# A change to a kernel

A Trainium2 kernel in raw Bass. Each change is traced through the code before it is run; then its result is given, and at the end why.

## The inputs

From the reference program:

~~~python
kernel_name = 'mk_seq_postln_d1_jaxref_r4_88f30e'
~~~

The reference program's inputs, by name, type and shape:

~~~text
L0_attn_x: float32 [16, 512, 256]
L0_attn_qkv_w: float32 [768, 256]
L0_attn_proj_w: float32 [256, 256]
L0_attn_proj_b: float32 [256]
L0_attn_slopes: float32 [16]
L0_ffn_routing_W: float32 [8, 256]
L0_ffn_expert_bias: float32 [8]
L0_ffn_sW1: float32 [256, 128]
L0_ffn_sb1: float32 [128]
L0_ffn_sW2: float32 [128, 256]
L0_ffn_sb2: float32 [256]
L0_ffn_rW1: float32 [8, 256, 128]
L0_ffn_rb1: float32 [8, 128]
L0_ffn_rW2: float32 [8, 128, 256]
L0_ffn_rb2: float32 [8, 256]
~~~

## The kernel

This version passes the check below. Parts that the changes do not touch are left out, as marked.

~~~python
from contextlib import ExitStack
import numpy as np
import concourse.bass as bass
from concourse import mybir
ALU = mybir.AluOpType
ACT = mybir.ActivationFunctionType
# ... lines 7 to 30 stand in the diff
    def get(self, k):
        return None if k < 0 else self[k]
class Queues:
    def __init__(self, nc, ctx):
# ... lines 35 to 48 stand in the diff
        for waits, fn, sem, inc in self.todo[engine]:
            for name, value in waits:
                if passed.get(name, 0) < value:
                    eng.wait_ge(self.sems[name], value)
                    passed[name] = value
            if fn is None:
                continue
            ins = fn(eng)
            if sem is not None:
                ins.then_inc(self.sems[sem], inc)
def build(nc, A, out):
    with ExitStack() as ctx:
        _build(nc, ctx, A, out)
def _build(nc, ctx, A, out):
    def sb(name, shape, dt=F32):
        return ctx.enter_context(nc.sbuf_tensor(name, shape, dt))
    def ps(name, shape, dt=F32):
        return ctx.enter_context(nc.psum_tensor(name, shape, dt))
# ... lines 67 to 83 stand in the diff
    ka = [sb(f"ka{i}", [128, 8, T], BF16) for i in range(3)]
    ee = sb("ee", [128, 3, 4, T])
    vv = [sb(f"vv{i}", [128, 4, H, 32]) for i in range(2)]
# ... lines 87 to 93 stand in the diff
    ebb = sb("ebb", [128, 4, E])
    sb2 = sb("sb2", [128, C])
    rb2 = sb("rb2", [E, C])
# ... lines 97 to 103 stand in the diff
    mB = sb("mB", [128, H, 128], F16)
    sl = sb("sl", [128, H])
    slp = sb("slp", [128, 2, H])
    slq = sb("slq", [128, 2, H], F16)
    negm = sb("negm", [128, 2, 4, 4])
# ... lines 109 to 121 stand in the diff
    rs = sb("rs", [128, 2, 4])
    half = sb("half", [128, 2, 32])
    rr = sb("rr", [128, 12, 4, E])
    rm = sb("rm", [128, 4, 4])
    wkey = sb("wkey", [128, 4, E])
    cT = sb("cT", [E, T])
    th = sb("th", [128, T])
    cf = sb("cf", [128, 2, T])
    zb = sb("zb", [128, T])
# ... lines 131 to 133 left out
    pV = ps("pV", [128, T])
    pG = ps("pG", [128, T])
    pD = [ps(f"pD{i}", [128, 2, C]) for i in range(2)]
    d_part = [dr(f"d_part{i}", [2, 3, H, D, T], BF16) for i in range(2)]
    d_bias = dr("d_bias", [2, 3, 3, H, T], BF16)
    d_m = dr("d_m", [2, 4, 4, 2, 4, 32], BF16)
    d_sum = [dr(f"d_sum{i}", [4, T], F32) for i in range(2)]
    d_comb = dr("d_comb", [E, T], F32)
# ... lines 142 to 145 left out
    def load_x(b, *w):
        return dma(z[:, :, :], A["x"][b].rearrange("(t p) c -> p t c", p=128), *w, s="l_x")
    xT_in = load_xT(0)
    dma(rope[:, 0, :], A["k_cos"], s="l_rope")
    l_rope = dma(rope[:, 1, :], A["k_sin"], s="l_rope")
    dma(sl[:, :], A["slopes"].rearrange("(a h) -> a h", a=1).broadcast_to([128, H]), s="l_sl", by="scalar")
    l_sl = dma(tri[:, :, :], A["k_tri"], s="l_sl", by="scalar")
    pos = ee[:, 0, 0, 0:384]
    hot = ee[:, 0, 1, 0:H]
    slc = sb("slc", [128, 1])
    dma(hot, A["k_hot"], s="l_pos", by="scalar")
    l_pos = dma(pos, A["k_pos"], s="l_pos", by="scalar")
    l_ind = []
    for i in range(3):
        for t_, n_, r_ in ((qa[i][96:105, :, :], "k_qind", 9), (ka[i][105:116, :, :], "k_kind", 11)):
            l_ind.append(dma(t_, A[n_].rearrange("r (a t) -> r a t", a=1).broadcast_to([r_, 8, T]),
                             s="l_ind", by="scalar"))
    l_id = None
# ... lines 164 to 170 stand in the diff
    dma(sb2[:, :], A["sb2"].rearrange("(a c) -> a c", a=1).broadcast_to([128, C]), s="l_w")
    for t in range(4):
        dma(ebb[:, t, :], A["eb"].rearrange("(a c) -> a c", a=1).broadcast_to([128, E]), s="l_w")
# ... lines 174 to 194 stand in the diff
    g1 = link(lambda e: e.tensor_copy(pb[:, 0, 0:384], pv_), g0)
    g2 = link(lambda e: e.tensor_tensor(pv_, pv_, pb[:, 0, 0:384], ALU.subtract), g1)
    g3 = link(lambda e: e.tensor_copy(pb[:, 1, 0:384], pv_), g2)
# ... lines 198 to 208 stand in the diff
            s=f"qk_in{k_ % 3}")
        return dma(qa[k_ % 3][105:114, :, :], d_bias[1].rearrange("r p h t -> (r p) h t")[:, hs_, :], b_w, *w,
                   s=f"qk_in{k_ % 3}")
# ... lines 212 to 226 stand in the diff
            t = pe(lambda e, c=c: e.matmul(pG[:, :], wqkv[:, c, col:col + 128], xT[:, c, :], start=(c == 0),
                                           stop=(c == 1)),
                   l_qkv, xT_in_of[b], g_free[0], s="s_g" if c else None)
        i = last["n"] % 2
# ... lines 231 to 269 stand in the diff
        bias_rows(unit, free)
        hs_ = slice((unit % 2) * 8, (unit % 2) * 8 + 8)
        for side in range(2):
            dst = (qa, ka)[side][unit % 3]
            for n, p in enumerate((QPART, KPART)[side]):
# ... lines 275 to 280 stand in the diff
                yield 427
                tk = pe(lambda e, c=c, t=t: e.matmul(pG[:, t * C:(t + 1) * C],
                                                     xT[:, c, (2 * j + t) * 128:(2 * j + t + 1) * 128],
                                                     wqkv[:, c, 512:768], start=(c == 0), stop=(c == 1)),
                        xT_in_of[b], g_free[0], s="s_g" if (t and c) else None)
        r = act(lambda e: e.copy(vv[b % 2][:, 2 * j:2 * j + 2, :, 0:16],
                                 pG[:, :].rearrange("p (k h d) -> p k h d", k=2, h=H)),
                tk, pv_done.get(4 * (b - 2) + 3), ones, s="s_v")
        g_free[0] = r
        v_ready[b] = r
        xT_read(b, tk)
    xT_left = [6] * NB
    def xT_read(b, tk):
        xT_left[b] -= 1
        if xT_left[b] == 0 and b + 1 < NB:
            xT_in_of[b + 1] = load_xT(b + 1, tk)
    xT_in_of = Done({0: xT_in})
    qk_in, part_in = Done(), Done()
    pv_done = Done()
    xr_in = Done({0: x_in})
    s_max, s_exp, s_ev = Done(), Done(), Done()
    m_in = Done()
    def s_tile(s):
        b, h, t = s // 64, (s // 4) % 16, s % 4
        unit, hu = s // 32, h % 8
        bank = pS[s % 2]
        qs = slice(t * 128, t * 128 + 128)
        pe(lambda e: e.matmul(bank[:, :], qa[unit % 3][0:114, hu, qs], ka[unit % 3][0:114, hu, :], start=True, stop=False),
           qk_in[unit], l_ind[-1], s_max.get(s - 2))
        tk = pe(lambda e: e.matmul(bank[:, qs], tri[:, 1, :], mB[:, h, :], start=False, stop=True), s_const,
                s="s_s")
        g, j = s // 16, (s // 4) % 4
        s_max[s] = dve(lambda e: e.tensor_reduce(negm[:, g % 2, j, t:t + 1], bank[:, :], AX, ALU.max, negate=True),
                       tk, m_split.get(g - 2), s="s_max", cost=640)
        if s % 16 == 15:
            later(lambda: m_rows(g))
    m_split, m_turned, m_out = Done(), Done(), Done()
    def m_rows(g):
        i = g % 2
        a = dve(lambda e: e.tensor_copy(mp[:, i, :, 0, :], negm[:, i, :, :]), s_max[16 * g + 15],
                m_turned.get(g - 2), s="s_mp")
        a = m_split[g] = dve(lambda e: e.tensor_tensor(mp[:, i, :, 1, :], negm[:, i, :, :], mp[:, i, :, 0, :],
                                                       ALU.subtract), a, s="s_mp")
        a = m_turned[g] = dve(lambda e: e.transpose(mT[:, i, :], mp[:, i, :, :, :].rearrange("p h a t -> p (h a t)")),
# ... lines 325 to 331 stand in the diff
        for j in range(4):
            m_in[g] = dma(qa[u % 3][114:116, h0 + j, :].rearrange("p (t a i) -> p t a i", t=4, a=4),
                          d_m[i][:, j].rearrange("a p t i -> p t a i"), w, st_done.get(u - 3), s=f"m_in{i}")
    def st_tile(u):
        g, kt, hh = u // 16, (u % 16) // 4, u % 4
        b, h = g // 4, (g % 4) * 4 + hh
        unit, hu = u // 32, h % 8
# ... lines 339 to 345 stand in the diff
        if u % 32 == 31:
            st_done[unit] = tk
        w = u // 4
        s_exp[u] = act(lambda e: e.activation(ee[:, w % 3, hh, :], bank[:, :], ACT.Exp, scale=0.25), tk,
                       pv_quad.get(w - 3), g4, *(quick_done if u < 12 else ()), s="s_exp")
    pv_quad = Done()
    rec_done = Done()
    att_done = Done()
    def pv_step(w):
        g, kt = w // 4, w % 4
        b = g // 4
        for hh in range(4):
            h = (g % 4) * 4 + hh
            tk = pe(lambda e, hh=hh, h=h: e.matmul(pV[32 * hh:32 * hh + 32, :], vv[b % 2][:, kt, h, :],
                                                   ee[:, w % 3, hh, :], start=(kt == 0), stop=(kt == 3)),
                    s_exp[4 * w + 3], v_ready[b], s_ev.get(g - 1), s="s_pv" if hh == 3 else None)
# ... lines 362 to 398 stand in the diff
        for t in range(2):
# ... lines 400 to 406 stand in the diff
        if j == 1:
# ... lines 408 to 417 stand in the diff
                           cost=640)
        g_free[0] = z_in[b, j]
        for t in (2 * j, 2 * j + 1):
            stats[b, 0, t] = dve(lambda e, t=t: e.bn_stats(st[:, 0, t, :], z[:, t, :]), z_in[b, j], s="s_st", cost=350)
    stats = Done()
    def rstd(b, k):
        a = None
        for t in range(4):
            a = dve(lambda e, t=t: e.bn_aggr(mv[:, k, t, :], st[:, k, t, :]), stats[b, k, t], s="s_st", cost=350)
        a = link(lambda e: e.tensor_scalar(ve[:, k, :], mv[:, k, :, 1], EPS, None, ALU.add), a)
        return pool(lambda e: e.tensor_tensor(rs[:, k, :], ve[:, k, :], half[:, 0, 0:4], ALU.pow), a, s_half,
# ... lines 429 to 452 stand in the diff
            for t in range(4):
# ... lines 454 to 479 stand in the diff
        g_free[0] = a
        a = link(lambda e: e.tensor_scalar(R(1), R(0), -1.0, None, ALU.mult), a)
# ... lines 482 to 487 stand in the diff
    def RB(i):
        return rm[:, i, :].rearrange("p (t a) -> p t a", a=1).broadcast_to([128, 4, E])
    route_u, cp_read, route_a, route_c = Done(), Done(), Done(), Done()
    def route_softplus(b):
        todo = [lambda e: e.tensor_scalar(R(1), R(3), 2.0, None, ALU.add),
                lambda e: e.reciprocal(R(2), R(1)),
                lambda e: e.tensor_tensor(R(4), R(3), R(2), ALU.mult),
                lambda e: e.tensor_tensor(R(5), R(4), R(4), ALU.mult),
                lambda e: e.tensor_scalar(R(6), R(5), 1.0 / 17, None, ALU.mult)]
        todo += [lambda e, n=n: e.scalar_tensor_tensor(R(6), R(6), 1.0 / n, R(5), ALU.add, ALU.mult)
                 for n in (15, 13, 11, 9, 7, 5, 3)]
        todo += [lambda e: e.scalar_tensor_tensor(R(6), R(6), 1.0, R(4), ALU.add, ALU.mult),
                 lambda e: e.tensor_scalar(R(1), R(0), 0.0, None, ALU.max),
                 lambda e: e.scalar_tensor_tensor(R(6), R(6), 2.0, R(1), ALU.mult, ALU.add)]
# ... lines 502 to 509 stand in the diff
            a = link(fn, a)
        if todo[LINKS:]:
            later(lambda: chain(todo[LINKS:], a, done))
        else:
            done(a)
    def route_top2(b):
        todo = []
        for n, src in ((0, 7), (1, 11)):
            todo += [lambda e, src=src: e.tensor_reduce(rm[:, 0, :], R(src), AX, ALU.max),
                     lambda e, src=src: e.tensor_tensor(R(1), R(src), RB(0), ALU.is_equal),
                     lambda e: e.tensor_tensor(R(2), R(1), wkey[:, :, :], ALU.mult),
                     lambda e: e.tensor_reduce(rm[:, 1, :], R(2), AX, ALU.max),
                     lambda e, n=n: e.tensor_tensor(R(8 + n), R(2), RB(1), ALU.is_equal)]
            if n == 0:
                todo.append(lambda e: e.scalar_tensor_tensor(R(11), R(8), -1e30, R(7), ALU.mult, ALU.add))
        todo += [lambda e: e.tensor_tensor(R(10), R(8), R(9), ALU.add),
# ... lines 526 to 532 stand in the diff
        for t in range(4):
            yield 178
            tk = pe(lambda e, t=t: e.transpose(pG[0:E, t * 128:t * 128 + 128], R(10)[:, t, :], idf[:, :]),
                    route_c[b], g_free[0], s="s_g" if t == 3 else None)
        cp_read[b] = tk
# ... lines 538 to 567 stand in the diff
        n = 9 * b + e_
        h_ = hs[n % 2]
        if e_ == 0:
            a = dve(lambda e: e.tensor_scalar(h_[:, :], zb[:, :], 0.5, None, ALU.mult), a, down.get(n - 2),
                    s="s_a", cost=350)
        else:
            a = dve(lambda e: e.tensor_tensor(h_[:, :], zb[:, :], cf[:, e_ % 2, :], ALU.mult), a, cf_in[n],
                    down.get(n - 2), s="s_a", cost=600)
        a_done[n] = a
        if 0 < e_ < 7:
            later(lambda: cf_load(b, e_ + 2, comb_w[b]))
        hs_in[n] = dve(lambda e: e.scalar_tensor_tensor(h_[:, :], th[:, :], 1.0, h_[:, :], ALU.add, ALU.mult),
                       a, r, s="s_hs", cost=620)
    z2_in = Done()
    def down_job(b, e_):
        n = 9 * b + e_
        for t in range(4):
            yield 427
            tk = pe(lambda e, t=t: e.matmul(pD[t // 2][:, t % 2, :], hs[n % 2][:, t * 128:t * 128 + 128],
                                            w2[:, e_, :], start=(e_ == 0 and t % 2 == 0), stop=False,
                                            skip_group_check=True),
                    hs_in[n], z2_in.get(b - 1), s="s_d" if t == 3 else None)
        down[n] = tk
        if e_ == 8:
            for t in range(4):
                yield 427
                tk = pe(lambda e, t=t: e.matmul(pD[t // 2][:, t % 2, :], cT[:, t * 128:t * 128 + 128], rb2[:, :],
# ... lines 595 to 612 stand in the diff
        for t in range(4):
# ... lines 614 to 720 stand in the diff
    def _(e):
        q.run("sync", e)
    @block.tensor
# ... lines 724 to 758 left out
def kernel(**inputs):
# ... lines 760 to 768 left out
    w1 = np.concatenate([i["L0_ffn_sW1"][None], i["L0_ffn_rW1"]])
# ... lines 770 to 772 left out
    rw = np.zeros((128, 2, 32), np.float32)
# ... lines 774 to 789 left out
~~~

## The check

Each version is built for the chip and then run in the instruction-level simulator with its race detector on. The run must end, and the outputs must be finite and agree with the reference within bounds. A version can fail by a data race, a semaphore race, a deadlock, NaN or inf, wrong values, a read of memory that it has not written, or a refusal by the build. The simulator fills memory that was never written with NaN and refuses most reads of bytes that still belong to an earlier tile. The race detector takes semaphore waits and drains, with what follows from them, as order. Queue order serves between TensorE's matmuls and transposes, except in the row-tile case below; on another engine it does not order a compute instruction's write after an earlier compute instruction's read, whatever the distance. It also counts as data races, when nothing orders them, two engines on one PSUM bank and 32-partition quadrant, reads included; two matmuls from different row tiles of one tiling mode into one bank and quadrant; and two Pool instructions in which different Q7 cores both read or both write the same 16 partitions, the cores being counted from each operand's start partition. A wait on an engine's compute instruction covers its earlier compute instructions. Most reads of SBUF or PSUM bytes last written under another tensor's name are refused, padding included.

## Change 1, to the kernel above

~~~diff
--- before.py
+++ after.py
@@ -7,24 +7,25 @@
 F32 = mybir.dt.float32
 BF16 = mybir.dt.bfloat16
 F16 = mybir.dt.float16
+F32R = mybir.dt.float32r
 AX = mybir.AxisListType.X
 NB, T, C = 16, 512, 256
 H, D = 16, 16
 E = 8
-LAG = 28
+LAG = 27
 PVLAG = 6
 NTILE = NB * 64
 ROWS = 116
 EPS = 1e-5
-RATE = 1250
-STEP = 1600
-QK_GAP = 8000
-URGENT = 16
-LINKS = 6
-TOP = 6
-DOWN = 2.5
-QK_AT = -8
-V_AT = 44
+RATE = 1500
+URGENT = 24
+AHEAD = 2021
+SLACK = 180
+LINKS = 4
+SHARE = 1300
+QK_AT = -7
+V_AT = 46
+LATENCY = 253
 QPART = (0, 0, 1, 1, 0, 2)
 KPART = (0, 1, 0, 1, 2, 0)
 class Done(dict):
@@ -35,14 +36,25 @@
         self.nc, self.ctx = nc, ctx
         self.sems, self.count = {}, {}
         self.todo = {e: [] for e in ("tensor", "vector", "scalar", "gpsimd", "sync")}
-    def put(self, engine, fn, waits=(), sem=None, inc=1):
+        self.free = dict.fromkeys(("tensor", "vector", "scalar", "gpsimd", "sync", "dma"), 0)
+        self.time = {}
+    def put(self, engine, fn, waits=(), sem=None, inc=1, cost=0):
         if sem is not None and sem not in self.sems:
             self.sems[sem] = self.ctx.enter_context(self.nc.semaphore(sem))
             self.count[sem] = 0
-        self.todo[engine].append((tuple(w for w in waits if w is not None), fn, sem, inc))
+        waits = tuple(w for w in waits if w is not None)
+        self.todo[engine].append((waits, fn, sem, inc))
+        start = max([self.free[engine]] + [self.time[w] for w in waits])
+        if inc == 16:
+            self.free[engine] = start
+            self.free["dma"] = max(self.free["dma"], start) + 480
+            end = self.free["dma"] + 2000
+        else:
+            end = self.free[engine] = start + cost
         if sem is None:
             return None
         self.count[sem] += inc
+        self.time[sem, self.count[sem]] = end + LATENCY
         return (sem, self.count[sem])
     def run(self, engine, eng):
         passed = {}
@@ -67,17 +79,18 @@
     def dr(name, shape, dt):
         return nc.dram_tensor(name, shape, dt, kind="Internal").ap()
     q = Queues(nc, ctx)
+    share = [0]
+    piece = [0]
     def pe(fn, *w, s=None):
-        return q.put("tensor", fn, w, s)
-    load = {"vector": 0, "scalar": 0}
+        cost, piece[0] = piece[0], 0
+        return q.put("tensor", fn, w, s, cost=cost)
     def dve(fn, *w, s=None, cost=110):
-        load["vector"] += cost
-        return q.put("vector", fn, w, s)
-    def act(fn, *w, s=None, cost=560):
-        load["scalar"] += cost
-        return q.put("scalar", fn, w, s)
-    def pool(fn, *w, s=None):
-        return q.put("gpsimd", fn, w, s)
+        share[0] += cost
+        return q.put("vector", fn, w, s, cost=cost)
+    def act(fn, *w, s=None, cost=500):
+        return q.put("scalar", fn, w, s, cost=cost)
+    def pool(fn, *w, s=None, cost=700):
+        return q.put("gpsimd", fn, w, s, cost=cost)
     def dma(dst, src, *w, s, by="sync"):
         return q.put(by, lambda e: e.dma_start(dst, src), w, s, 16)
     qa = [sb(f"qa{i}", [128, 8, T], BF16) for i in range(3)]
@@ -87,7 +100,7 @@
     xT = sb("xT", [128, 2, T])
     wqkv = sb("wqkv", [128, 2, 768])
     wp = sb("wp", [128, 4, C])
-    w1 = sb("w1", [128, 9, 2, 128])
+    w1 = [sb(f"w1_{i}", [128, 9, 2, 128]) for i in range(2)]
     w2 = sb("w2", [128, 9, C])
     rw = sb("rw", [128, 2, 32])
     b1 = sb("b1", [128, 9])
@@ -97,7 +110,7 @@
     rope = sb("rope", [128, 2, T])
     raw = sb("raw", [128, T])
     sh = sb("sh", [128, T])
-    parts = [sb(f"parts{i}", [128, 3, T], BF16) for i in range(2)]
+    parts = [sb("parts", [128, 3, T], BF16)]
     idf = sb("idf", [128, 128])
     tri = sb("tri", [128, 2, 128], BF16)
     mA = sb("mA", [128, 2, H, 128], F16)
@@ -109,13 +122,13 @@
     mp = sb("mp", [128, 2, 4, 2, 4], BF16)
     mT = sb("mT", [128, 2, 32], BF16)
     lgT = sb("lgT", [128, 128])
-    pvs = sb("pvs", [128, 8, T])
+    pvs = sb("pvs", [128, 5, T])
     rb = sb("rb", [128, 2, T])
     sc = sb("sc", [128, 2, 16])
     scr = sb("scr", [128, 2, 16])
     z = sb("z", [128, 4, C])
     x1 = [sb(f"x1_{i}", [128, 4, C]) for i in range(2)]
-    x1T = sb("x1T", [128, 2, T])
+    x1T = [sb(f"x1T_{i}", [128, 2, T]) for i in range(2)]
     st = sb("st", [128, 2, 4, 6])
     mv = sb("mv", [128, 2, 4, 2])
     ve = sb("ve", [128, 2, 4])
@@ -164,7 +177,10 @@
     l_id = dma(idf[:, :], A["k_idf"], s="l_id")
     x_in = load_x(0)
     dma(wp[:, :, :], A["wp"], s="l_w")
-    dma(w1[:, :, :, :], A["w1"], s="l_w")
+    stage = ((x1[0][:, :, :].rearrange("p t c -> p (t c)"), slice(0, 4)),
+             (x1[1][:, :, :].rearrange("p t c -> p (t c)"), slice(4, 8)), (th[:, 0:C], slice(8, 9)))
+    for t_, e_ in stage:
+        dma(t_.rearrange("p (e c n) -> p e c n", c=2, n=128), A["w1"][:, e_], s="l_w")
     dma(w2[:, :, :], A["w2"], s="l_w")
     dma(rw[:, :, :], A["rwT"], s="l_w")
     dma(b1[:, :], A["b1"], s="l_w")
@@ -174,21 +190,21 @@
     dma(rb2[:, :], A["rb2"], s="l_w")
     l_w = dma(wkey[:, :, :], A["k_key"], s="l_w")
     def link(fn, *w):
+        share[0] += 100
         return dve(fn, *w, s="s_link")
     ones = [dve(lambda e, i=i: e.memset(vv[i][:, :, :, 16:32], 1.0), s="s_set") for i in range(2)][-1]
     k = link(lambda e: e.tensor_scalar(slp[:, 0, :], sl[:, :], -32.0, None, ALU.mult), l_sl)
     k = link(lambda e: e.tensor_scalar(slq[:, 0, :], slp[:, 0, :], 65504.0, -65504.0, ALU.min, ALU.max), k)
     k = link(lambda e: e.tensor_tensor(slp[:, 1, :], slp[:, 0, :], slq[:, 0, :], ALU.subtract), k)
     k = link(lambda e: e.tensor_scalar(slq[:, 1, :], slp[:, 1, :], 65504.0, -65504.0, ALU.min, ALU.max), k)
+    c_ready = k
     def spread(dst, m, p):
         v = tri[:, m, :].rearrange("p (a j) -> p a j", a=1).broadcast_to([128, H, 128])
         c = slq[:, p, :].rearrange("p (h a) -> p h a", a=1).broadcast_to([128, H, 128])
-        return dve(lambda e: e.tensor_tensor(dst, v, c, ALU.mult), k, s="s_set")
+        return dve(lambda e: e.tensor_tensor(dst, v, c, ALU.mult), c_ready, s="s_set", cost=2200)
     spread(mB[:, :, :], 0, 0)
-    for p in range(2):
-        spread(mA[:, p, :, :], 1, p)
     pv_ = ee[:, 1, 0, 0:384]
-    pb = parts[0]
+    pb = cf[:, :, :].rearrange("p a t -> p (a t)").bitcast(BF16)[:, 0:1536].rearrange("p (a t) -> p a t", a=3)
     g0 = link(lambda e: e.tensor_tensor(hot, sl[:, :], hot, ALU.mult), l_pos, l_sl)
     g0 = link(lambda e: e.tensor_reduce(slc[:, :], hot, AX, ALU.add), g0)
     g0 = link(lambda e: e.tensor_scalar(pv_, pos, slc[:, 0:1], 32.0, ALU.mult, ALU.mult), g0)
@@ -198,11 +214,8 @@
     g4 = link(lambda e: e.tensor_tensor(pb[:, 2, 0:384], pv_, pb[:, 1, 0:384], ALU.subtract), g3)
     b_w = None
     for p in range(3):
-        for side in range(2):
-            for r in range(3):
-                b_w = dma(d_bias[side, r, p].rearrange("h (c e) -> (h c) e", c=8),
-                          pb[:, p, (side * 3 + r) * 64:(side * 3 + r + 1) * 64], g4, s="b_w")
-    l_bias = None
+        b_w = dma(d_bias[:, :, p].rearrange("s r h (c e) -> (h c) (s r) e", c=8),
+                  pb[:, p, 0:384].rearrange("p (k e) -> p k e", k=6), g4, s="b_w")
     def bias_rows(k_, *w):
         hs_ = slice((k_ % 2) * 8, (k_ % 2) * 8 + 8)
         dma(ka[k_ % 3][96:105, :, :], d_bias[0].rearrange("r p h t -> (r p) h t")[:, hs_, :], b_w, *w,
@@ -212,15 +225,23 @@
     dve(lambda e: e.memset(half[:, 0, :], -0.5), s="s_set")
     s_half = dve(lambda e: e.memset(half[:, 1, :], 0.5), s="s_set")
     def weights():
+        for p in range(2):
+            s_mA.append(spread(mA[:, p, :, :], 1, p))
+        w1_in = None
+        for t_, e_ in stage:
+            v = [w[:, e_, :, :].rearrange("p e c n -> p (e c n)") for w in w1]
+            k = link(lambda e, t_=t_, v=v: e.tensor_copy(v[0].bitcast(F32R), t_), l_w)
+            w1_in = link(lambda e, t_=t_, v=v: e.tensor_tensor(v[1].bitcast(F32R), t_, v[0], ALU.subtract), k)
+        s_w1.append(w1_in)
         s_w.append(link(lambda e: e.tensor_scalar(rb2[:, :], rb2[:, :], 2.0, None, ALU.mult), l_w))
-    s_w = []
+    s_w, s_mA, s_w1 = [], [], []
     s_const = s_half
     g_free = [None]
-    last = {"parts": [b_w, None], "n": 0}
+    last = {"parts": None, "n": 0}
     v_ready = Done()
     st_done = Done()
     SWAP = [(i // 16) * 16 + (i % 16 + 8) % 16 for i in range(32)]
-    def qk_tile(b, half_, side, quick=False):
+    def qk_tile(b, half_, side, quick=0):
         col = side * 256 + half_ * 128
         for c in range(2):
             yield 854
@@ -231,39 +252,50 @@
         last["n"] += 1
         unit = 2 * b + half_
         xT_read(b, t)
-        k_ = "quick", i
-        if not quick:
-            k_ = "usual"
-        R_ = ee[:, 2, i, :] if quick else raw[:, :]
+        k_ = ("quick", i) if quick == 2 else "usual"
+        R_ = ee[:, 2, i, :] if quick == 2 else raw[:, :]
+        if quick < 2:
+            raw_free.clear()
         r = act(lambda e: e.copy(R_, pG[:, :]), t, last.get(k_), s="s_raw")
         g_free[0] = r
-        later(lambda: qk_rotate(unit, side, i, r, k_))
-    def qk_rotate(unit, side, i, r, k_):
-        P = parts[i]
-        quick = k_ != "usual"
-        raw_, sh_ = (ee[:, 2, i, :], ee[:, 2, 2 + i, :]) if quick else (raw[:, :], sh[:, :])
+        later(lambda: qk_rotate(unit, side, i, r, k_, quick), r)
+    def qk_rotate(unit, side, i, r, k_, quick):
+        P = parts[0]
+        raw_, sh_ = (ee[:, 2, i, :], ee[:, 2, 2 + i, :]) if quick == 2 else (raw[:, :], sh[:, :])
         s_ = dve(lambda e: e.stream_shuffle(sh_, raw_, SWAP), r, last.get(k_), s="s_sh", cost=620)
         on, sem = (dve, "s_link") if quick else (pool, "s_rope")
-        a = on(lambda e: e.tensor_tensor(raw_, raw_, rope[:, 0, :], ALU.mult), s_, l_rope, s=sem)
-        c = on(lambda e: e.tensor_tensor(sh_, sh_, rope[:, 1, :], ALU.mult), s_, s=sem)
-        on(lambda e: e.tensor_tensor(P[:, 0, :], raw_, sh_, ALU.add), a, c, last["parts"][i], s=sem)
-        a = on(lambda e: e.tensor_tensor(raw_, raw_, sh_, ALU.add), c, (sem, q.count[sem]), s=sem)
-        a = on(lambda e: e.tensor_tensor(P[:, 1, :], raw_, P[:, 0, :], ALU.subtract), a, s=sem)
-        a = on(lambda e: e.tensor_tensor(raw_, raw_, P[:, 0, :], ALU.subtract), a, s=sem)
-        a = on(lambda e: e.tensor_tensor(P[:, 2, :], raw_, P[:, 1, :], ALU.subtract), a, s=sem)
-        last[k_] = a
-        if quick:
-            quick_done.append(a)
-        later(lambda: parts_out(unit, side, i, a), 3 if quick else 7)
+        before = [s_]
+        def step(cost, fn, *w):
+            before[0] = on(fn, before[0], *w, s=sem, cost=cost)
+        steps = [lambda: step(1250, lambda e: e.tensor_tensor(raw_, raw_, rope[:, 0, :], ALU.mult), l_rope),
+                 lambda: step(1250, lambda e: e.tensor_tensor(sh_, sh_, rope[:, 1, :], ALU.mult)),
+                 lambda: step(1880, lambda e: e.tensor_tensor(P[:, 0, :], raw_, sh_, ALU.add), last["parts"]),
+                 lambda: step(1250, lambda e: e.tensor_tensor(raw_, raw_, sh_, ALU.add)),
+                 lambda: step(1880, lambda e: e.tensor_tensor(P[:, 1, :], raw_, P[:, 0, :], ALU.subtract)),
+                 lambda: step(1250, lambda e: e.tensor_tensor(raw_, raw_, P[:, 0, :], ALU.subtract)),
+                 lambda: step(1880, lambda e: e.tensor_tensor(P[:, 2, :], raw_, P[:, 1, :], ALU.subtract))]
+        def some(steps):
+            while steps and (quick or q.free["gpsimd"] <= clock() + AHEAD):
+                steps.pop(0)()
+            if steps:
+                return later(lambda: some(steps))
+            last[k_] = before[0]
+            if quick == 2:
+                quick_done.append(before[0])
+            later(lambda: parts_out(unit, side, i, before[0]), before[0])
+            if quick < 2:
+                raw_free.append(before[0])
+        some(steps)
+    raw_free = [None]
     quick_done = []
     def parts_out(unit, side, i, a):
         b, half_ = unit // 2, unit % 2
-        P = parts[i]
+        P = parts[0]
         hs_ = slice(half_ * 8, half_ * 8 + 8)
         for p in range(3):
             w = dma(d_part[b % 2][side, p, hs_].rearrange("h d t -> (h d) t"), P[:, p, :], a, qk_in.get(unit - 4),
-                    s=f"p_w{i}")
-        last["parts"][i] = w
+                    s="p_w")
+        last["parts"] = w
         part_in[unit, side] = w
     def assemble(unit):
         free = st_done.get(unit - 3)
@@ -275,6 +307,10 @@
                 qk_in[unit] = dma(dst[16 * n:16 * n + 16, :, :],
                                   d_part[unit // 2 % 2][side, p, hs_].rearrange("h d t -> d h t"),
                                   part_in[unit, side], free, s=f"qk_in{unit % 3}")
+    def assemble_when(unit):
+        if (unit, 1) in part_in:
+            return assemble(unit)
+        later(lambda: assemble_when(unit))
     def v_tiles(b, j):
         for t in range(2):
             for c in range(2):
@@ -325,7 +361,7 @@
                               a, m_out.get(g - 2), s="s_mT")
         w = dma(d_m[i].rearrange("a h p t i -> (a h p t) i"), mT[:, i, :], a, m_in.get(g - 2), s=f"m_w{i}")
         m_out[g] = w
-        later(lambda: m_rows_in(g, w), 2)
+        later(lambda: m_rows_in(g, w), w)
     def m_rows_in(g, w):
         i = g % 2
         u, h0 = g // 2, (g % 2) * 4
@@ -339,7 +375,7 @@
         bank = pT[u % 2]
         ks = slice(kt * 128, kt * 128 + 128)
         pe(lambda e: e.matmul(bank[:, :], ka[unit % 3][0:ROWS, hu, ks], qa[unit % 3][0:ROWS, hu, :], start=True, stop=False),
-           m_in[g], s_exp.get(u - 2))
+           m_in[g], s_exp.get(u - 2), s_mA[1])
         for p in range(2):
             tk = pe(lambda e, p=p: e.matmul(bank[:, ks], tri[:, 0, :], mA[:, p, h, :], start=False, stop=(p == 1)),
                     s="s_t" if p else None)
@@ -362,37 +398,37 @@
         pv_quad[w] = tk
         if kt == 3:
             pv_done[g] = tk
-            s_ev[g] = act(lambda e: e.copy(pvs[:, g % 8, :], pV[:, :]), tk, proj_done.get(b - 2), s="s_ev")
+            s_ev[g] = act(lambda e: e.copy(pvs[:, g % 5, :], pV[:, :]), tk, proj_done.get((g - 5) // 4), s="s_ev")
             sums_out(g)
     proj_done = Done()
     def sums_out(g):
         i = g % 2
-        a = dma(d_sum[i][:, :], pvs[16:128:32, g % 8, :], s_ev[g], sum_in.get(g - 2), s=f"sum_w{i}")
-        later(lambda: sums_in(g, a), 2)
+        a = dma(d_sum[i][:, :], pvs[16:128:32, g % 5, :], s_ev[g], sum_in.get(g - 2), s=f"sum_w{i}")
+        later(lambda: sums_in(g, a), a)
     def sums_in(g, a):
         i = g % 2
         sum_in[g] = dma(sc[:, i, :], d_sum[i].rearrange("k (c e) -> (k c) e", e=16), a, rec.get(g - 2),
                         s=f"sum_in{i}")
-        later(lambda: reciprocals(g), 3)
+        later(lambda: reciprocals(g), sum_in[g])
     sum_in, rec, rec_w = Done(), Done(), Done()
     def reciprocals(g):
         i = g % 2
         a = rec[g] = dve(lambda e: e.reciprocal(scr[:, i, :], sc[:, i, :]), sum_in[g], rec_w.get(g - 2), s="s_rec")
         a = rec_w[g] = dma(d_rec[i].rearrange("k (c e) -> (k c) e", e=16), scr[:, i, :], a, rec_done.get(g - 2),
                            s=f"rec_w{i}")
-        later(lambda: reciprocals_in(g, a), 2)
+        later(lambda: reciprocals_in(g, a), a)
     def reciprocals_in(g, a):
         i = g % 2
         for hh in range(4):
             rec_done[g] = dma(rb[32 * hh:32 * hh + 32, i, :], d_rec[i][hh:hh + 1].broadcast_to([32, T]), a,
                               att_done.get(g - 2), s=f"rec_in{i}")
-        later(lambda: scale_att(g), 3)
+        later(lambda: scale_att(g), rec_done[g])
     def scale_att(g):
-        i = g % 8
+        i = g % 5
         att_done[g] = dve(lambda e: e.tensor_tensor(pvs[:, i, :], pvs[:, i, :], rb[:, g % 2, :], ALU.mult), rec_done[g],
                           s="s_att", cost=640)
         if g % 4 == 3:
-            push(1, proj_job, g // 4, 0)
+            push(lambda: (att_done[g], xr_in[g // 4]), proj_job, g // 4, 0)
     z_in = Done()
     out_w = Done()
     def proj_job(b, j):
@@ -400,7 +436,7 @@
             for g in range(4):
                 yield 427
                 tk = pe(lambda e, t=t, g=g: e.matmul(pG[:, t * C:(t + 1) * C],
-                                                     pvs[:, 4 * (b % 2) + g,
+                                                     pvs[:, (4 * b + g) % 5,
                                                          (2 * j + t) * 128:(2 * j + t + 1) * 128],
                                                      wp[:, g, :], start=(g == 0), stop=(g == 3)),
                         att_done[4 * b + 3], l_w, g_free[0], s="s_g" if (t and g == 3) else None)
@@ -408,10 +444,9 @@
             proj_done[b] = tk
         early(lambda: residual(b, j, tk))
         if j == 0:
-            push(1, proj_job, b, 1)
+            push(lambda: (z_in[b, 0],), proj_job, b, 1)
         else:
-            later(lambda: norm1_stats(b), 2)
-            later(lambda: norm1(b), 5)
+            later(lambda: norm1_stats(b), tk)
     def residual(b, j, tk):
         zz = z[:, 2 * j:2 * j + 2, :].rearrange("p t c -> p (t c)")
         z_in[b, j] = dve(lambda e: e.tensor_tensor(zz, pG[:, :], zz, ALU.add), tk, xr_in[b], s="s_z",
@@ -429,24 +464,29 @@
                     s="s_pow")
     def norm1_stats(b):
         x1_rs[b] = rstd(b, 0)
+        later(lambda: norm1(b), x1_rs[b])
     def norm1(b):
         if b > 1 and b - 2 not in out_w:
             return later(lambda: norm1(b))
+        if b > 1 and q.time[out_w[b - 2]] > clock():
+            return later(lambda: norm1(b), out_w[b - 2])
         a = x1_rs[b]
         for t in range(4):
             n = dve(lambda e, t=t: e.tensor_scalar(x1[b % 2][:, t, :], z[:, t, :], mv[:, 0, t, 0:1], rs[:, 0, t:t + 1],
-                                                   ALU.subtract, ALU.mult), a, out_w.get(b - 2), s="s_x1", cost=200)
+                                                   ALU.subtract, ALU.mult), a, s_w1[0], out_w.get(b - 2), s="s_x1", cost=200)
         x1_in[b] = n
         if b + 1 < NB:
             xr_in[b + 1] = load_x(b + 1, n)
-        push(2, turn_job, b, 0)
+        push(lambda: (n, up_done.get(b - 1)), turn_job, b, 0)
     x1_rs, x1_in, x1T_in, ffn_read = Done(), Done(), Done(), Done()
     def turn_job(b, c):
         for t in range(4):
             yield 178
             tk = pe(lambda e, t=t: e.transpose(pG[:, t * 128:t * 128 + 128], x1[b % 2][:, t, c * 128:c * 128 + 128],
                                                idf[:, :]), x1_in[b], g_free[0], s="s_g" if t == 3 else None)
-        r = act(lambda e: e.copy(x1T[:, c, :], pG[:, :]), tk, up_done.get(b - 1), s="s_x1T")
+        r = act(lambda e: e.copy(x1T[0][:, c, :].bitcast(F32R), pG[:, :]), tk, up_done.get(b - 1), s="s_x1T")
+        r = dve(lambda e: e.tensor_tensor(x1T[1][:, c, :].bitcast(F32R), pG[:, :], x1T[0][:, c, :], ALU.subtract),
+                r, s="s_x1l", cost=640)
         g_free[0] = r
         x1T_in[b] = r
         if c == 1:
@@ -454,26 +494,26 @@
                 r = pool(lambda e, t=t: e.tensor_tensor(x1[b % 2][:, t, :], x1[b % 2][:, t, :], sb2[:, :], ALU.add), tk, l_w,
                          s="s_x1b")
             x1b[b] = r
-            push(2, route_job, b)
-            push(2, up_job, b, 0)
+            push(lambda: (x1T_in[b],), route_job, b)
+            push(lambda: (x1T_in[b], down.get(9 * b - 2)), up_job, b, 0)
         else:
-            push(1, turn_job, b, 1)
+            push(lambda: (), turn_job, b, 1)
     x1b = Done()
     def route_job(b):
-        yield 480
-        for c in range(2):
+        yield 960
+        for n in range(4):
             for t in range(4):
-                tk = pe(lambda e, t=t, c=c: e.matmul(pG[32 * t:32 * t + 32, 0:128], rw[:, c, :],
-                                                     x1T[:, c, t * 128:t * 128 + 128], start=(c == 0), stop=(c == 1)),
-                        x1T_in[b], g_free[0], s="s_g" if (t == 3 and c) else None)
-        push(2, route_turn, b)
+                tk = pe(lambda e, t=t, n=n: e.matmul(pG[32 * t:32 * t + 32, 0:128], rw[:, n // 2, :],
+                                                     x1T[n % 2][:, n // 2, t * 128:t * 128 + 128], start=(n == 0),
+                                                     stop=(n == 3)),
+                        x1T_in[b], g_free[0], s="s_g" if (t == 3 and n == 3) else None)
+        push(lambda: (lg_in[b],), route_turn, b)
         g_free[0] = lg_in[b] = act(lambda e: e.copy(lgT[:, :], pG[:, 0:128]), tk, lg_read.get(b - 1), s="s_lgT")
     def route_turn(b):
         yield 180
         tk = pe(lambda e: e.transpose(pG[:, 0:128], lgT[:, :], idf[:, :]), lg_in[b], g_free[0], s="s_g")
         lg_read[b] = tk
         early(lambda: route_logits(b, tk))
-        later(lambda: route_softplus(b), 2)
     def route_logits(b, tk):
         a = link(lambda e: e.tensor_tensor(R(0), pG[:, 0:128].rearrange("p (t e) -> p t e", t=4)[:, :, 0:E],
                                            ebb[:, :, :], ALU.add), tk, cp_read.get(b - 1))
@@ -482,6 +522,7 @@
         a = link(lambda e: e.tensor_tensor(R(2), R(0), R(1), ALU.min), a)
         a = act(lambda e: e.activation(R(3), R(2), ACT.Exp), a, s="s_u")
         route_u[b] = a
+        later(lambda: route_softplus(b), a)
     lg_in, lg_read = Done(), Done()
     def R(i):
         return rr[:, i, :, :]
@@ -502,8 +543,8 @@
         def done(a):
             route_a[b] = pool(lambda e: e.tensor_tensor(R(7).rearrange("p t e -> p (t e)"),
                                                         R(6).rearrange("p t e -> p (t e)"), half[:, 1, :], ALU.pow),
-                              a, s="s_pow")
-            later(lambda: route_top2(b), TOP)
+                              a, s="s_pow", cost=5300)
+            later(lambda: route_top2(b), route_a[b])
         chain(todo, route_u[b], done)
     def chain(todo, a, done):
         for fn in todo[:LINKS]:
@@ -526,7 +567,7 @@
                  lambda e: e.scalar_tensor_tensor(R(10), R(10), 0.5, R(7), ALU.mult, ALU.mult)]
         def done(a):
             route_c[b] = a
-            push(1, cT_job, b)
+            push(lambda: (a, ffn_read.get(b - 1)), cT_job, b)
         chain(todo, route_a[b], done)
     cT_in = Done()
     def cT_job(b):
@@ -538,30 +579,35 @@
         r = act(lambda e: e.copy(cT[:, :], pG[0:E, 0:T]), tk, ffn_read.get(b - 1), s="s_cT")
         g_free[0] = r
         w = dma(d_comb, cT[:, :], r, s="comb_w")
-        later(lambda: (cf_load(b, 1, w), cf_load(b, 2, w)), 2)
+        later(lambda: (cf_load(b, 1, w), cf_load(b, 2, w)), w)
         comb_w[b] = w
-        push(4, up_job, b, 1)
+        push(lambda: (cf_in[9 * b + 1], down[9 * b - 1 if b else 0]), up_job, b, 1)
     def cf_load(b, e_, w):
         n = 9 * b + e_
-        cf_in[n] = dma(cf[:, e_ % 2, :], d_comb[e_ - 1:e_].broadcast_to([128, T]), w, a_done.get(n - 2 if e_ > 2 else n - 3),
+        cf_in[n] = dma(cf[:, e_ % 2, :], d_comb[e_ - 1:e_].broadcast_to([128, T]), w, b_w,
+                       a_done.get(n - 2 if e_ > 2 else n - 3),
                        s=f"cf_in{e_ % 2}")
     up_done, th_in = Done(), Done()
     a_done, comb_w, cf_in, hs_in, down = Done(), Done(), Done(), Done(), Done()
     def up_job(b, e_):
         n = 9 * b + e_
         for c in range(2):
-            yield 854
-            tk = pe(lambda e, c=c: e.matmul(pG[:, :], w1[:, e_, c, :], x1T[:, c, :], start=(c == 0), stop=(c == 1)),
-                    x1T_in[b], l_w, g_free[0], s="s_g" if c else None)
+            yield 650
+            for k, (i, j) in enumerate(((0, 0), (0, 1), (1, 0))):
+                tk = pe(lambda e, c=c, i=i, j=j, k=k: e.matmul(pG[:, :], w1[i][:, e_, c, :].bitcast(F32R),
+                                                               x1T[j][:, c, :].bitcast(F32R),
+                                                               start=(c == 0 and k == 0), stop=(c == 1 and k == 2)),
+                        x1T_in[b], s_w1[0], g_free[0], s="s_g" if (c and k == 2) else None)
         a = act(lambda e: e.activation(zb[:, :], pG[:, :], ACT.Identity, bias=b1[:, e_:e_ + 1]), tk, l_w,
                 a_done.get(n - 1), th_in.get(n - 1), s="s_zb")
         g_free[0] = a
-        r = act(lambda e: e.activation(th[:, :], zb[:, :], ACT.Tanh, scale=0.5), a, hs_in.get(n - 1), s="s_th")
+        r = act(lambda e: e.activation(th[:, :], zb[:, :], ACT.Tanh, scale=0.5), a, s_w1[0], hs_in.get(n - 1),
+                s="s_th")
         th_in[n] = r
-        later(lambda: gate(b, e_, a, r))
-        push(DOWN, down_job, b, e_)
+        later(lambda: gate(b, e_, a, r), r)
+        push(lambda: (hs_in[n], z2_in.get(b - 1)), down_job, b, e_)
         if 0 < e_ < 8:
-            push(1, up_job, b, e_ + 1)
+            push(lambda: (cf_in[n + 1], a_done[n], down[n - 1]), up_job, b, e_ + 1)
         if e_ == 8:
             up_done[b] = tk
     def gate(b, e_, a, r):
@@ -595,18 +641,19 @@
                                                 start=False, stop=True, skip_group_check=True),
                         s_w[0], s="s_d" if t == 3 else None)
             ffn_read[b] = tk
-            early(lambda: residual2(b, tk))
-            later(lambda: norm2_stats(b), 2)
-            later(lambda: norm2(b), 5)
-    def residual2(b, tk):
-        for j in range(2):
-            xx = x1[b % 2][:, 2 * j:2 * j + 2, :].rearrange("p t c -> p (t c)")
-            z2_in[b] = dve(lambda e, j=j, xx=xx: e.tensor_tensor(
-                xx, pD[j][:, :, :].rearrange("p t c -> p (t c)"), xx, ALU.add), tk, x1b[b], s="s_z2", cost=640)
-            for t in (2 * j, 2 * j + 1):
-                stats[b, 1, t] = dve(lambda e, t=t: e.bn_stats(st[:, 1, t, :], x1[b % 2][:, t, :]), z2_in[b], s="s_st", cost=350)
+            early(lambda: residual2(b, tk, 0))
+            later(lambda: residual2(b, tk, 1), tk)
+            later(lambda: norm2_stats(b), tk)
+    def residual2(b, tk, j):
+        xx = x1[b % 2][:, 2 * j:2 * j + 2, :].rearrange("p t c -> p (t c)")
+        z2_in[b] = dve(lambda e: e.tensor_tensor(xx, pD[j][:, :, :].rearrange("p t c -> p (t c)"), xx, ALU.add),
+                       tk, x1b[b], s="s_z2", cost=640)
+        for t in (2 * j, 2 * j + 1):
+            stats[b, 1, t] = dve(lambda e, t=t: e.bn_stats(st[:, 1, t, :], x1[b % 2][:, t, :]), z2_in[b],
+                                 s="s_st", cost=350)
     def norm2_stats(b):
         x2_rs[b] = rstd(b, 1)
+        later(lambda: norm2(b), x2_rs[b])
     x2_rs = Done()
     def norm2(b):
         a = x2_rs[b]
@@ -614,107 +661,124 @@
             n = dve(lambda e, t=t: e.tensor_scalar(x1[b % 2][:, t, :], x1[b % 2][:, t, :], mv[:, 1, t, 0:1], rs[:, 1, t:t + 1],
                                                    ALU.subtract, ALU.mult), a, s="s_o", cost=200)
         out_w[b] = dma(out[b].rearrange("(t p) c -> p t c", p=128), x1[b % 2][:, :, :], n, s="out_w")
-    slot, clock, number = [-1], [0], [0]
+    slot, number = [-1], [0]
     first, soon, ready, running = [], [], [], []
-    g_from, qk_from = [0], [0]
+    g_from = [0]
+    def clock():
+        return q.free["tensor"]
     def early(fn):
         first.append(fn)
-    def later(fn, n=1):
-        soon.append((slot[0] + 1, clock[0] + (n - 1) * STEP, fn))
-    def push(n, fn, *a, from_slot=0):
+    def later(fn, after=None):
+        soon.append((slot[0] + 1, after, fn))
+    def push(after, fn, *a):
         number[0] += 1
-        ready.append((max(slot[0] + 1, from_slot), clock[0] + (n - 1) * STEP, number[0], fn, a))
+        ready.append((slot[0] + 1, after, number[0], fn, a))
+    def passed(after, slack=0):
+        return after is None or q.time[after] <= clock() + slack
     def rank(j):
         if j[3] == down_job:
             return (0, j[2])
         return (2 if j[3] in (qk_tile, v_tiles) and slot[0] < j[0] + URGENT else 1, j[2])
-    def pick():
-        for j in sorted(ready, key=rank):
-            if j[3] == proj_job and j[4][0] not in xr_in or j[3] in (qk_tile, v_tiles) and j[4][0] not in xT_in_of:
-                continue
-            if j[0] <= slot[0] and j[1] <= clock[0] and (j[3] != qk_tile or j[4][-1] or qk_from[0] <= clock[0]) \
-                    and (j[3] == down_job or g_from[0] <= slot[0]):
-                ready.remove(j)
-                return j[3], j[3](*j[4])
-        return None
+    def can(j):
+        if j[0] > slot[0] or (j[3] != down_job and g_from[0] > slot[0]):
+            return False
+        try:
+            return all(passed(t, SLACK) for t in j[1]())
+        except KeyError:
+            return False
     def spend(budget):
         while budget > 0:
             if not running:
-                j = pick()
+                j = min((j for j in ready if can(j)), key=rank, default=None)
                 if j is None:
-                    return min(budget, 0)
-                running.extend(j + (next(j[1]),))
+                    return 0
+                ready.remove(j)
+                job = j[3](*j[4])
+                running.extend((j[3], job, next(job)))
             fn, job, cost = running
             budget -= cost
-            clock[0] += cost
+            piece[0] = cost
             try:
                 running[2] = next(job)
             except StopIteration:
                 running.clear()
                 if fn != down_job:
                     g_from[0] = slot[0] + 1
-                    if fn == qk_tile:
-                        qk_from[0] = clock[0] + QK_GAP
         return budget
     def turn():
         slot[0] += 1
+        share[0] = 0
         while first:
             first.pop(0)()
     def settle():
-        due = [j for j in soon if j[0] <= slot[0] and j[1] <= clock[0]]
-        for j in due:
-            soon.remove(j)
-        for j in due:
-            j[2]()
-    for side in range(2):
-        push(1, qk_tile, 0, 0, side, True)
+        for j in list(soon):
+            if j[0] <= slot[0] and share[0] < SHARE and passed(j[1]):
+                soon.remove(j)
+                j[2]()
+    def qk_after(b, quick):
+        return (xT_in_of[b],) if quick == 2 else (xT_in_of[b], raw_free[0] if raw_free else {}[0])
+    def push_qkv(b, quick=0, halves=(0, 1)):
+        for half_ in halves:
+            for side in range(2):
+                push(lambda: qk_after(b, quick), qk_tile, b, half_, side, quick)
+    def push_v(b):
+        for j in range(2):
+            push(lambda: (xT_in_of[b], pv_done.get(4 * (b - 2) + 3)), v_tiles, b, j)
+    push_qkv(0, 2, halves=(0,))
     while ready or running or soon:
         turn()
         settle()
         spend(1e9)
-        clock[0] += STEP
+        q.free["tensor"] += 500
     assemble(0)
-    for side in range(2):
-        push(1, qk_tile, 0, 1, side, True)
-    for j in range(2):
-        push(1, v_tiles, 0, j)
+    push_qkv(0, 2, halves=(1,))
+    push_v(0)
     later(weights)
-    base = slot[0] + 1
-    wants = {20: lambda: assemble(1)}
+    plan = {}
+    def at(s, fn, *a):
+        plan.setdefault(s, []).append((fn, a))
+    at(20, assemble_when, 1)
     for b in range(NB - 1):
-        wants[64 * b + 54] = lambda b=b: assemble(2 * b + 2)
-        wants[64 * b + 62] = lambda b=b: assemble(2 * b + 3)
-    for b in range(NB - 1):
-        for n in range(4):
-            push(1, qk_tile, b + 1, n // 2, n % 2, False, from_slot=base + (64 * b + QK_AT if b else 4))
-        for j in range(2):
-            push(1, v_tiles, b + 1, j, from_slot=base + 64 * b + V_AT)
-    ready.sort()
-    credit, s = 0, -1
-    while s < NTILE or ready or running or soon or first:
-        s += 1
+        for h_ in range(2):
+            at(64 * b + QK_AT if b else 3, push_qkv, b + 1, 0 if b else h_, (h_,))
+        at(64 * b + V_AT, push_v, b + 1)
+        at(64 * b + 54, assemble_when, 2 * b + 2)
+        at(64 * b + 62, assemble_when, 2 * b + 3)
+    def held(s):
+        u, v = s - LAG, s - LAG - PVLAG
+        w = v // 4
+        step = v >= 0 and v % 4 == 0 and w < NTILE // 4
+        return (s < NTILE and s // 32 not in qk_in or 0 <= u < NTILE and u // 16 not in m_in
+                or step and w // 16 not in v_ready or step and w % 4 == 3 and w >= 20 and (w // 4 - 5) // 4 not in proj_done)
+    credit, s, late = 0, 0, 0
+    while s < NTILE + LAG + PVLAG or ready or running or soon or first:
         turn()
-        start = clock[0]
-        load.update(vector=0, scalar=0)
-        if s < NTILE:
+        start = clock()
+        go = not held(s)
+        if go and s < NTILE:
+            piece[0] = 270
             s_tile(s)
-            clock[0] += 290
-        if 0 <= s - LAG < NTILE:
+        if go and 0 <= s - LAG < NTILE:
+            piece[0] = 330
             st_tile(s - LAG)
-            clock[0] += 340
         settle()
-        if s in wants:
-            wants[s]()
         v = s - LAG - PVLAG
         credit = min(credit, RATE) + RATE
-        if v >= 0 and v % 4 == 0 and v // 4 < NTILE // 4:
-            pv_step(v // 4)
-            credit -= 930
-            clock[0] += 930
+        if go:
+            for fn, a in plan.get(s, ()):
+                fn(*a)
+            if v >= 0 and v % 4 == 0 and v // 4 < NTILE // 4:
+                piece[0] = 930
+                pv_step(v // 4)
+                credit -= 930
+            s += 1
+        late = 0 if go else late + 1
+        assert late < 200
         if s >= NTILE + LAG:
             credit = 3000
         credit = spend(credit)
-        clock[0] = max(clock[0], start + max(700, 1.06 * max(load.values())))
+        if clock() == start:
+            q.free["tensor"] += 300
     q.put("sync", None, (out_w[NB - 1],))
     block = ctx.enter_context(nc.Block())
     @block.sync
~~~

### Trace

1. The diff in order.
- Constants: F32R, LAG 28→27, new RATE, URGENT, AHEAD, SLACK, SHARE, LATENCY. `put` gains a time model.
- `pe`/`dve`/`act`/`pool` pass costs. `w1` becomes two tensors, `parts` goes from two buffers to one, `pvs` from 8 slots to 5, `x1T` to two tensors.
- Weights are staged through `x1[0]`, `x1[1]` and `th`. The mA spreads move into `weights()`. `pb` moves from `parts[0]` onto `cf`. The bias DMAs become three.
- `last["parts"]` becomes one scalar, initially None. `qk_tile`/`qk_rotate` gain levels of `quick` and deferred steps. `parts_out` uses the single semaphore `p_w`.
- `assemble_when` is added. `st_tile` waits on `s_mA[1]`. `sums_out`, `scale_att` and `proj_job` use modulo 5.
- `norm1`, turn, route, up and down jobs take token conditions. `x1T[1]` holds a low part, and the up matmuls are split in three.
- `residual2` is split by `j`. The scheduler `later`/`push`/`settle`/`spend` is rewritten, and the main loop gains `held`.

2. Space. `w1` adds 9·2·128·4 = 9216 bytes and `x1T` adds 4096. `parts` gives back 3072 and `pvs` 6144. Net growth is 4096 bytes per partition, while the full total cannot be formed from the printed lines. No refusal is shown.

3. Staging: do the first `x1` and `th` writers overtake the split? `norm1` waits on `s_w1[0]`, and the Tanh writing `th` has `a, s_w1[0]`. That value is the last link of the `stage` loop, which reads `t_` in both instructions; a wait on a DVE instruction covers its earlier ones. Closed.

4. `pb` on `cf`: 2·512 fp32 is 2048 BF16 elements, of which 1536 are viewed. The bias DMAs read it, and `cf_load` now waits on `b_w`, the last value of that semaphore (3·16 = 48), so all three have landed. Closed.

5. `pvs` with five slots. At g = 5, slot 0 is rewritten by `s_ev[5]`, which waits on `proj_done.get(0)`. At g = 8, slot 3 belonged to g = 3, again batch 0: (8−5)//4 = 0. At g = 9, slot 4 belonged to g = 4, batch 1, and (9−5)//4 = 1. At g = 63, slot 3 belonged to g = 58, batch 14. The `.get` must find a token: `held` blocks w % 4 == 3, w ≥ 20 (g ≥ 5) until it is in `proj_done`. Closed.

6. Up matmuls: x1T[0] and x1T[1] are both written through F32R views. The DVE low part reads one PSUM operand and one SBUF operand. The ACT read of pG precedes it through wait `r`, so the two engines do not share the bank unordered. `g_free` takes the DVE token, which covers both. Closed.

7. The single `parts` buffer. Writers are the `step` lambdas for `P[:, 0, :]`, `P[:, 1, :]` and `P[:, 2, :]`. The readers outside these steps are the three DMAs in `parts_out`, which wait on `a` and then set `last["parts"] = w`. The only write-after-read wait is `last["parts"]` on the `P[:, 0, :]` step, evaluated when the lambda runs. Question: is `parts_out` of one tile always put before the next tile's steps?

8. Start-up by hand. `push_qkv(0, 2, halves=(0,))` pushes side 0 and side 1. With `quick == 2`, `qk_after` returns only `(xT_in_of[b],)`, with no `raw_free`. Say side 0 runs in slot k and the tensor clock ends at X. Then `g_from[0] = k + 1`, and the loop adds 500. Its copy token has time about X + 253 + 500 + 253 = X + 1006.
- Slot k+1, clock X+500: the side 0 rotation is not yet due. Side 1's tile passes `can` and runs, taking 1708; its clock ends at X+2208 and its copy token is about X+3214. Its `qk_rotate` enters `soon`.
- Slot k+2, clock X+2708: side 0's rotation runs. `quick` is truthy, so `some` issues all seven steps at once on DVE, with `last["parts"]` None. `parts_out(0, 0, ...)` goes into `soon` with `before[0]`, whose modelled time is at least X + 1006 + 620 + 4·1250 + 3·1880 plus eight latencies, above X+14000.
- Slot k+4, clock X+3708: side 1's rotation passes and is issued. `last["parts"]` is still None, as no `parts_out` has run.

9. Could `share` or list order save it? `share[0]` is reset in each `turn()`. Side 1's rotation was appended to `soon` before side 0's `parts_out`, and its token is due more than 10000 earlier. So side 1's steps are put first. A busier DVE queue only makes `parts_out` later. The order is fixed when the kernel is built.

10. What the machine has then. DVE: side 0 writes P three times, then immediately side 1's shuffle and seven operations, whose `P[:, 0, :]` write waits only on DVE's own chain and `l_rope`. Sync: side 0's DMAs read `P[:, p, :]` after side 0's last DVE token. Nothing orders those reads before side 1's write of the same bytes. The Trainium skill's DMA page says that data is known landed only at the full completion count, and DVE waits for no `p_w` count here. The old code kept `parts[i]` separate for i = 0 and 1, which covered exactly this pair; now `P = parts[0]` for both. This is a data race.

11. A correlate: `p_w` is shared too. Side 0's three DMAs bring it to 48 and side 1's to 96. `assemble(0)` waits for 48 for side 0 while side 1's DMAs are not ordered behind side 0's completion, so other increments could meet that wait. This comes later in the run than the DVE write over P.

12. Steady state, quick = 0: `qk_after` needs `raw_free[0]`, appended only after the last step, with `parts_out` queued on the same token. The next rotation lies a whole tile and a copy later, so `last["parts"]` is set by then. The exposure is confined to the level-2 pairs at start.

13. Weighing: the unordered pair on `parts` arises on the first two tiles on every schedule, before any semaphore ambiguity on `p_w` and before wrong values could be compared. The forecast is a data race between side 0's output DMA and side 1's DVE write of `P[:, 0, :]`.

Verdict before the run: it fails with a data race (chance of passing: 5 in 100).

### Result

The version failed with a data race.

~~~text
RaceCondition: Single-core race (core 0)
WRITE(parts) without proper synchronization with prior op READ(parts) that updates p_w to 16, but this WRITE only waited on p_w >= 0. The prior op is SDMA packets on HWDGE queue of SP (qSPDynamicHW) engines 0,1,2,3,4,5,6,7,8,9,10,11,12,13,14,15 (#23 on engine 0).
Prior Instruction I-77 :  SP DMACopy wait:S[s_link]>=18 out=[dt.bfloat16@d_part0_set:[[512, 128], [1, 512]]] in=[dt.bfloat16@parts_set:[[1536, 128], [1, 512]]] queue=qSPDynamicHW mode=Copy oob_is_err=True cce_op=AluOpType.bypass single_packet=False ant_dge_precooked=True  update:S[p_w]+=16
Current Instruction I-14158 : DVE TensorTensor wait:S[s_link]>=20 out=[dt.bfloat16@parts_set:[[1536, 128], [1, 512]]] in=[dt.float32@ee_set+4608:[[6144, 128], [1, 512]], dt.float32@ee_set+5632:[[6144, 128], [1, 512]]] op=AluOpType.add  update:S[s_link]++1
~~~

## Trying a fix

Step 8 found this fault, and step 9 the order. I-77 is the side 0 DMA of `parts_out` that brings `p_w` to 16; I-14158 is side 1's `P[:, 0, :]` add at `s_link` 20, put while `last["parts"]` was still None, hence `p_w >= 0`.

~~~diff
--- before.py
+++ after.py
@@ -261,4 +261,7 @@
         later(lambda: qk_rotate(unit, side, i, r, k_, quick), r)
     def qk_rotate(unit, side, i, r, k_, quick):
+        if last.get("busy"):
+            return later(lambda: qk_rotate(unit, side, i, r, k_, quick))
+        last["busy"] = True
         P = parts[0]
         raw_, sh_ = (ee[:, 2, i, :], ee[:, 2, 2 + i, :]) if quick == 2 else (raw[:, :], sh[:, :])
@@ -297,4 +300,5 @@
                     s="p_w")
         last["parts"] = w
+        last["busy"] = False
         part_in[unit, side] = w
     def assemble(unit):
~~~

A rotation now starts only after the previous `parts_out` has been put, so its first write of `P` waits on that tile's full `p_w` count. That also orders later `p_w` increments behind earlier ones, for both start-up pairs and the first Pool tile. No space is added, and `held` keeps unit 1 back until its late rotation is done. The remaining risk is a second fault in the rewritten scheduler, such as a `.get` that finds no token. Chance of passing: 80 in 100.

The patched version passed the check.

The run confirms that, on this schedule, holding each rotation until the previous `parts_out` is put closes the race; the patched version was not run on a chip. It cures the fault and keeps the single buffer. Side 1's first write of `P` loses its overlap with side 0's DMAs. No run isolated the case of the first Pool tile. `ffn_read.get(b - 1)` in `cT_job` is also looked up at emission, but `ffn_read` is a `Done`, whose `get` raises `KeyError` on a missing token for an index of 0 or more, where `last["parts"]` silently gave None.

## Why change 1 failed

The rule that decides the case is the DMA page's: only the full increment shows that a DMA has finished. In this kernel an engine's instruction that overwrites its source bytes is therefore to be ordered after that count, by a wait on it or on something that follows it. In this code the wait takes a token, which must exist when the writer is put.

The earlier passing kernel was protected at these lines by `parts[i]` with i alternating, so the two tiles of a start-up pair wrote different bytes.

A chip is exposed too: a late DMA would send side 1's values. Whether it would be late was not run.

The trace in hindsight. Steps 8 to 10 decided it, by the real cause.

Step 8's "clock ends at X+2208" is false: side 1's matmuls wait on `g_free[0]`, timed X+1006, so the clock ends at X+2714. Its copy token is X+3720, not "about X+3214". Slot k+2 starts at X+3214, not "X+2708", and slot k+4 at X+4214, not "X+3708". The order stands.

Step 10's "and `l_rope`" is false: that wait belongs to the first multiply.

Step 12's "needs `raw_free[0]`, appended only after the last step" is false for the first `quick=0` tile: `raw_free = [None]` passes at once, so "confined to the level-2 pairs" was not shown.

Step 11's doubt about the shared `p_w` is sound, but no run reported it. The patched version keeps `p_w` shared and puts side 1's DMAs behind the full count of side 0's, through the wait on the first write of `P`.

To carry over. When buffers are merged and the reuse wait is a token looked up at emission time, check that the callback which stores the token is emitted before the next writer, starting with the first tiles and the initial `None`, or that another wait orders that writer.
